# A change to a kernel

A Trainium2 kernel in raw Bass. Each change is traced through the code before it is run; then its result is given, and at the end why.

## The reference

~~~python
import numpy as np
import jax
import jax.numpy as jnp
def _softmax(x, axis=-1):
    return jax.nn.softmax(x, axis=axis)
def _gelu(x):
    return jax.nn.gelu(x, approximate=True)
def _silu(x):
    return jax.nn.silu(x)
def _sigmoid(x):
    return jax.nn.sigmoid(x)
def _layernorm(x, axis=-1, eps=1e-05):
    m = jnp.mean(x, axis=axis, keepdims=True)
    v = jnp.var(x, axis=axis, keepdims=True)
    return (x - m) / jnp.sqrt(v + eps)
def _scatter_add(tgt, idx, src, axis=0):
    return tgt.at[idx].add(src)
def _segment_sum(src, seg, n):
    return jax.ops.segment_sum(src, seg, n)
kernel_name = 'mk_adj_preln_d1_adj_r2_4ea8b2'
def setup_inputs(seed: int=0):
    np.random.seed(seed)
    _w = jnp.asarray
    def _rec_inputs():
        import jax
        import jax.numpy as jnp
        _gk = jax.random.key(seed)
        x = -0.0002928 + 1 * jax.random.normal(jax.random.fold_in(_gk, 1), (8192, 128), jnp.float32)
        _w = (1.0 + jnp.arange(8192, dtype=jnp.float32)) ** (-0.5)
        _w = _w / _w.mean()
        _pij = jnp.clip(0.000488281 * _w[:, None] * _w[None, :], 0.0, 1.0)
        _a = jax.random.uniform(jax.random.fold_in(_gk, 2), (8192, 8192)) < _pij
        _a = jnp.logical_or(_a, jnp.eye(8192, dtype=bool))
        _af = _a.astype(jnp.float32)
        _af = _af * jax.random.uniform(jax.random.fold_in(_gk, 3), (8192, 8192), jnp.float32, 0.05, 1)
        adj = _af
        return (x, adj)
    x, adj = _rec_inputs()
    def _L0_gnn_setup():
        import jax, jax.numpy as jnp
        import numpy as np
        N, D_IN, D_OUT = (8192, 128, 128)
        key = jax.random.key(seed)
        k1, k2, k3, k4 = jax.random.split(key, 4)
        x = jax.random.normal(k1, (N, D_IN), dtype=jnp.float32)
        adj = jax.random.uniform(k2, (N, N), dtype=jnp.float32)
        W = jax.random.normal(k3, (D_IN, D_OUT), dtype=jnp.float32) / np.sqrt(D_IN)
        b = jax.random.normal(k4, (D_OUT,), dtype=jnp.float32) * 0.01
        return {'x': x, 'adj': adj, 'W': W, 'b': b}
    _L0_gnn_all = _L0_gnn_setup()
    _L0_gnn_in = {k: v for k, v in _L0_gnn_all.items() if k in ('W', 'b')}
    del _L0_gnn_all
    return {'x': x, 'adj': adj, 'L0_gnn_W': _L0_gnn_in['W'], 'L0_gnn_b': _L0_gnn_in['b']}
def reference(x, adj, L0_gnn_W, L0_gnn_b):
    import jax
    import jax.numpy as jnp
    def _L0_gnn_ref(x, adj, W, b):
        import jax, jax.numpy as jnp
        import numpy as np
        N, D_IN, D_OUT = (8192, 128, 128)
        support = jnp.matmul(x, W)
        out = jnp.matmul(adj, support) + b
        return jax.nn.relu(out)
    h = jnp.maximum(_layernorm(x, axis=-1), 0.0)
    x = x + _L0_gnn_ref(h, adj, L0_gnn_W, L0_gnn_b)
    return x
_drawn_inputs = setup_inputs
def setup_inputs(seed=0):
    import zlib
    import numpy as np
    out = dict(_drawn_inputs(seed))
    spreads = {}
    factors = {'L0_gnn_b': 8.0}
    for name, (base, spread) in spreads.items():
        noise = np.random.default_rng([zlib.crc32(name.encode()), seed]).standard_normal(out[name].shape)
        drawn = base * np.exp(spread * noise) if base else spread * noise
        out[name] = jnp.asarray(drawn.astype(out[name].dtype))
    for name, factor in factors.items():
        out[name] = (out[name] * factor).astype(out[name].dtype)
    return out
~~~

## The kernel

This version passes the check below. Lines that stand in the diff are not repeated here, as marked.

~~~python
# ... lines 1 to 3 stand in the diff
P = 128
BANK = 512
N = 8192
TILES = N // P
COL_BLOCKS = N // BANK
PSUM_BANKS = 8
WIDTHS = [6, 2, 6, 2]
DEPTHS = [1, 3, 1, 3]
FIRST_BLOCK = [0, 6, 8, 14]
FIRST_BANK = [0, 6, 0, 6]
STEPS = [-(-TILES // d) for d in DEPTHS]
FIRST_STEP = [sum(STEPS[:g]) for g in range(len(WIDTHS))]
ALL_STEPS = sum(STEPS)
# ... lines 17 to 24 stand in the diff
PROJECT_AFTER, RELU_AFTER, STORE_AFTER = 1, 4, 9
OUT_SLOTS = 2
EPS = 1e-5
ALU = mybir.AluOpType
ACT = mybir.ActivationFunctionType
AXIS = mybir.AxisListType
F32 = mybir.dt.float32
F32R = mybir.dt.float32r
def group_of(t):
    return max(g for g in range(len(WIDTHS)) if FIRST_STEP[g] <= t)
# ... lines 35 to 40 stand in the diff
    for g in range(len(WIDTHS) - 1):
        for c in range(WIDTHS[g]):
            if FIRST_STEP[g + 1] + DRAIN_AT[c] + after == t:
                return FIRST_BLOCK[g] + c
    return None
# ... lines 46 to 52 stand in the diff
        def sem(name):
            return ctx.enter_context(nc.semaphore(name))
        raw = sb("raw", [P, RAW_SLOTS, WIDEST])
        high = sb("high", [P, HIGH_SLOTS, WIDEST], F32R)
        low = sb("low", [P, LOW_SLOTS, WIDEST], F32R)
        h_high = sb("h_high", [P, TILES, P], F32R)
        h_low = sb("h_low", [P, TILES, P], F32R)
        x_sb = sb("x_sb", [P, X_SLOTS, BANK])
        z_sb = sb("z_sb", [P, Z_SLOTS, BANK])
        squares = sb("squares", [P, 4, P])
        neg_sum = sb("neg_sum", [P, TILES])
        neg_mean = sb("neg_mean", [P, TILES])
        sum_squares = sb("sum_squares", [P, TILES])
# ... lines 66 to 71 stand in the diff
        bias = sb("bias", [P, 1])
        sum_high = sb("sum_high", [P, OUT_SLOTS, BANK], F32R)
# ... lines 74 to 87 stand in the diff
        var_ready = sem("var_ready")
        rstd_ready = sem("rstd_ready")
        z_ready = sem("z_ready")
        h_high_ready = sem("h_high_ready")
# ... lines 92 to 101 stand in the diff
        products_done = sem("products_done")
        closing_products = sem("closing_products")
        sum_high_ready = sem("sum_high_ready")
        sum_low_ready = sem("sum_low_ready")
        projected = sem("projected")
        relu_ready = sem("relu_ready")
        output_ready = sem("output_ready")
        stored = [sem(f"stored{s}") for s in range(X_SLOTS)]
        block = ctx.enter_context(nc.Block())
# ... lines 111 to 169 stand in the diff
                n = drained_at(t, STORE_AFTER)
                if n is not None:
                    store(n)
            for t in range(ALL_STEPS, ALL_STEPS + STORE_AFTER):
                n = drained_at(t, STORE_AFTER)
                if n is not None:
                    store(n)
            for n in range(FIRST_BLOCK[-1], COL_BLOCKS):
                load_residual(n)
            for n in range(FIRST_BLOCK[-1], COL_BLOCKS):
                store(n)
            for s in range(X_SLOTS):
                sp.wait_ge(stored[s], 16 * (COL_BLOCKS // X_SLOTS))
        @block.gpsimd
        def _(pool):
            nc.gpsimd.memset(minus_half[:, :], -0.5).then_inc(constants_ready, 1)
            pool.wait_ge(constants_ready, 1)
            for j, (first, end) in enumerate(BATCHES):
# ... lines 188 to 196 stand in the diff
                                            x_sb[:, x_slot(j), cols],
                                            neg_mean[:, t:t + 1], rstd[:, t:t + 1],
                                            ALU.add, ALU.mult).then_inc(z_ready, 1)
# ... lines 200 to 226 stand in the diff
                nc.scalar.activation(sum_high[:, n % OUT_SLOTS, :], banks[:, bank_of(n), :],
                                     ACT.Copy).then_inc(sum_high_ready, 1)
            def relu(n):
                act.wait_ge(projected, n + 1)
                if n >= OUT_SLOTS:
# ... lines 232 to 275 stand in the diff
                    sum_to_high(n)
                n = drained_at(t, RELU_AFTER)
                if n is not None:
                    relu(n)
            for c in range(WIDTHS[-1]):
                act.wait_ge(closing_products, c + 1)
                sum_to_high(FIRST_BLOCK[-1] + c)
            for c in range(WIDTHS[-1]):
                relu(FIRST_BLOCK[-1] + c)
        @block.vector
# ... lines 286 to 324 stand in the diff
                                        sum_high[:, n % OUT_SLOTS, :].bitcast(F32),
                                        ALU.subtract).then_inc(sum_low_ready, 1)
            def add_x(n):
                dve.wait_ge(relu_ready, n + 1)
# ... lines 329 to 377 stand in the diff
                n = drained_at(t, RELU_AFTER)
                if n is not None:
                    add_x(n)
            for c in range(WIDTHS[-1]):
                sum_to_low(FIRST_BLOCK[-1] + c)
            for c in range(WIDTHS[-1]):
                add_x(FIRST_BLOCK[-1] + c)
        @block.tensor
        def _(pe):
            def product(t, c, k, h, tile, slot, start=False, stop=False):
                g = group_of(t)
                at = (c * depth_of(t) + k) * BANK
# ... lines 390 to 401 stand in the diff
                if n == 0:
                    pe.wait_ge(W_low_ready, 1)
                pe.wait_ge(sum_low_ready, n + 1)
                nc.tensor.matmul(out, W_high[:, :], sum_high[:, slot, :], start=True, stop=False)
# ... lines 406 to 446 stand in the diff
                    project(n)
# ... lines 448 to 458 stand in the diff
            for c in range(WIDTHS[g]):
                project(FIRST_BLOCK[g] + c)
def kernel(x, adj, L0_gnn_W, L0_gnn_b):
    import numpy as np
    import concourse.bacc as bacc
# ... lines 464 to 486 stand in the diff
~~~

## The check

Each version is built for the chip and then run in the instruction-level simulator with its race detector on. The run must end, and the outputs must be finite and agree with the reference within bounds. A version can fail by a data race, a semaphore race, a deadlock, NaN or inf, wrong values, a read of memory that it has not written, or a refusal by the build. The simulator fills memory that was never written with NaN and refuses most reads of bytes that still belong to an earlier tile.

## Change 1, to the kernel above

~~~diff
--- before.py
+++ after.py
@@ -1,3 +1,4 @@
+import itertools
 from contextlib import ExitStack
 import concourse.bass as bass
 from concourse import mybir
@@ -17,8 +18,9 @@
 LAST = ALL_STEPS - 1
 RAW_SLOTS, HIGH_SLOTS, LOW_SLOTS = 4, 3, 2
 WIDEST = max(w * d for w, d in zip(WIDTHS, DEPTHS)) * BANK
-OPENING = [1, 1, 2, 2]
 BATCHES = [(0, 1), (1, 4)] + [(t, t + 4) for t in range(4, TILES, 4)]
+EARLY = 4
+WARMING = 8
 X_SLOTS = 4
 Z_SLOTS = 2
 DRAIN_AT = [3, 6, 8, 11, 13, 16]
@@ -35,6 +37,46 @@
 def depth_of(t):
     g = group_of(t)
     return min(DEPTHS[g], TILES - (t - FIRST_STEP[g]) * DEPTHS[g])
+def split_of(t):
+    if t == 0:
+        return [1, 1, 2, 2]
+    if t < 6:
+        return [2, 2, 2]
+    if t < 32:
+        return [3, 3]
+    g = group_of(t)
+    return [1] * WIDTHS[g] if t == LAST else [WIDTHS[g]]
+def blocks_of(t, i):
+    start = sum(split_of(t)[:i])
+    return range(start, start + split_of(t)[i])
+def columns_of(t, i):
+    blocks = blocks_of(t, i)
+    deep = depth_of(t) * BANK
+    return slice(blocks[0] * deep, (blocks[-1] + 1) * deep)
+HALVED_BEFORE = [0, 0]
+def halved(t, i=None):
+    while len(HALVED_BEFORE) <= t:
+        HALVED_BEFORE.append(HALVED_BEFORE[-1] + len(split_of(len(HALVED_BEFORE) - 1)))
+    return HALVED_BEFORE[t] + (len(split_of(t)) if i is None else i + 1)
+def landed(t, i):
+    return 16 * len([s for s in range(t % RAW_SLOTS, t + 1, RAW_SLOTS) if i < len(split_of(s))])
+def squares_at(t):
+    if t in (2, 3):
+        return 3, range(8 + (t - 2) * 2, 10 + (t - 2) * 2)
+    j = t // 4 + 3
+    if t >= 4 and t % 4 in (1, 2) and j < len(BATCHES):
+        at = BATCHES[j][0] + (t % 4 - 1) * 2
+        return j, range(at, at + 2)
+    return None
+def mean_at(t):
+    j = 3 if t == 1 else t // 4 + 3 if t >= 4 and t % 4 == 0 else None
+    return j if j is not None and j < len(BATCHES) else None
+def variance_at(t):
+    j = 3 if t == 3 else t // 4 + 3 if t >= 4 and t % 4 == 2 else None
+    return j if j is not None and j < len(BATCHES) else None
+def rectified_at(t):
+    j = t // 4 + 2 if t % 4 == 2 else None
+    return j if j is not None and j < len(BATCHES) else None
 def x_slot(j):
     return max(j - 1, 0) % X_SLOTS
 def drained_at(t, after):
@@ -46,7 +88,7 @@
 def bank_of(n):
     g = max(g for g in range(len(WIDTHS)) if FIRST_BLOCK[g] <= n)
     return FIRST_BANK[g] + n - FIRST_BLOCK[g]
-def gnn_layer(nc, x_rows, x_blocks, adj_groups, W, b, out_blocks):
+def gnn_layer(nc, x_batches, x_blocks, adj_piece, W, b, out_blocks):
     with ExitStack() as ctx:
         def sb(name, shape, dt=F32):
             return ctx.enter_context(nc.sbuf_tensor(name, shape, dt))
@@ -66,6 +108,10 @@
         var_eps = sb("var_eps", [P, TILES])
         minus_half = sb("minus_half", [P, TILES])
         rstd = sb("rstd", [P, TILES])
+        warm = sb("warm", [P, P])
+        h_first = sb("h_first", [P, P])
+        stats = sb("stats", [P, 5, 6])
+        moments = sb("moments", [P, 5, 2])
         W_sb = sb("W_sb", [P, P])
         W_high = sb("W_high", [P, P], F32R)
         W_low = sb("W_low", [P, P], F32R)
@@ -74,14 +120,20 @@
         sum_low = sb("sum_low", [P, OUT_SLOTS, BANK], F32R)
         relu_out = sb("relu_out", [P, OUT_SLOTS, BANK])
         banks = ctx.enter_context(nc.psum_tensor("banks", [P, PSUM_BANKS, BANK], F32))
-        raw_landed = [sem(f"raw_landed{s}") for s in range(RAW_SLOTS)]
-        opening_landed = [sem(f"opening_landed{i}") for i in range(len(OPENING))]
-        closing_landed = [sem(f"closing_landed{c}") for c in range(WIDTHS[-1])]
+        raw_landed = [[sem(f"raw_landed{s}_{i}") for i in range(4 if s == 0 else 3)] for s in range(RAW_SLOTS)]
         x_landed = [sem(f"x_landed{s}") for s in range(X_SLOTS)]
         x_first_landed = sem("x_first_landed")
         res_landed = [sem(f"res_landed{s}") for s in range(X_SLOTS)]
         params_landed = sem("params_landed")
         constants_ready = sem("constants_ready")
+        warm_ready = sem("warm_ready")
+        stats_ready = sem("stats_ready")
+        moments_ready = sem("moments_ready")
+        centre_ready = sem("centre_ready")
+        centred = sem("centred")
+        h_first_ready = sem("h_first_ready")
+        early_high = sem("early_high")
+        early_low = sem("early_low")
         summed = sem("summed")
         mean_ready = sem("mean_ready")
         squared = sem("squared")
@@ -92,10 +144,6 @@
         h_low_ready = sem("h_low_ready")
         W_high_ready = sem("W_high_ready")
         W_low_ready = sem("W_low_ready")
-        opening_high = sem("opening_high")
-        opening_low = sem("opening_low")
-        closing_high = sem("closing_high")
-        closing_low = sem("closing_low")
         high_ready = sem("high_ready")
         low_ready = sem("low_ready")
         high_used = sem("high_used")
@@ -111,59 +159,45 @@
         def columns(t):
             g = group_of(t)
             return WIDTHS[g] * depth_of(t) * BANK
-        def landed(t):
-            return 16 * len([s for s in range(1, t + 1) if s % RAW_SLOTS == t % RAW_SLOTS])
         def x_landed_count(j):
             return 16 * len([i for i in range(1, j + 1) if x_slot(i) == x_slot(j)])
         @block.sync
         def _(sp):
             def load_x(j):
-                if j > X_SLOTS:
-                    sp.wait_ge(z_ready, BATCHES[j - X_SLOTS][1])
-                first, end = BATCHES[j]
-                at = first % 4
-                into = x_sb[:, x_slot(j), at * P:(at + end - first) * P]
-                sp.dma_start(into, x_rows[:, first * P:end * P]) \
-                  .then_inc(x_first_landed if j == 0 else x_landed[x_slot(j)], 16)
+                if j == 5:
+                    sp.wait_ge(centred, EARLY)
+                    sp.wait_ge(squared, BATCHES[1][1] - BATCHES[1][0])
+                if j > 5:
+                    sp.wait_ge(z_ready, BATCHES[j - X_SLOTS][1] - EARLY)
+                sp.dma_start(x_sb[:, x_slot(j), :], x_batches[j]).then_inc(x_landed[x_slot(j)], 16)
+            def load_piece(t, i):
+                sp.dma_start(raw[:, t % RAW_SLOTS, columns_of(t, i)], adj_piece(t, i)) \
+                  .then_inc(raw_landed[t % RAW_SLOTS][i], 16)
             def load_residual(n):
                 if n < X_SLOTS:
-                    sp.wait_ge(z_ready, TILES)
+                    sp.wait_ge(z_ready, TILES - EARLY)
                 else:
                     sp.wait_ge(stored[n % X_SLOTS], 16 * (n // X_SLOTS))
                 sp.dma_start(x_sb[:, n % X_SLOTS, :], x_blocks[n]).then_inc(res_landed[n % X_SLOTS], 16)
             def store(n):
                 sp.wait_ge(output_ready, n + 1)
                 sp.dma_start(out_blocks[n], x_sb[:, n % X_SLOTS, :]).then_inc(stored[n % X_SLOTS], 16)
-            load_x(0)
-            start = 0
-            for i, width in enumerate(OPENING):
-                cols = slice(start * BANK, (start + width) * BANK)
-                sp.dma_start(raw[:, 0, cols], adj_groups[0][0][:, cols]).then_inc(opening_landed[i], 16)
-                start += width
-                if i == 0:
-                    load_x(1)
-                if i == 1:
-                    load_x(2)
-                if i == 2:
-                    load_x(3)
-            sp.dma_start(W_sb[:, :], W).then_inc(params_landed, 16)
-            sp.dma_start(bias[:, :], b).then_inc(params_landed, 16)
+            for i in range(len(split_of(0))):
+                load_piece(0, i)
             for t in range(1, ALL_STEPS):
-                g = group_of(t)
-                s = t - FIRST_STEP[g]
-                if g == 0 and s % 4 == 1 and s // 4 + 4 < len(BATCHES):
-                    load_x(s // 4 + 4)
-                if t >= RAW_SLOTS:
-                    sp.wait_ge(low_ready, t - RAW_SLOTS + 1)
-                if t == LAST:
-                    half = columns(t) // WIDTHS[g]
-                    for c in range(WIDTHS[g]):
-                        cols = slice(c * half, (c + 1) * half)
-                        sp.dma_start(raw[:, t % RAW_SLOTS, cols], adj_groups[g][s][:, cols]) \
-                          .then_inc(closing_landed[c], 16)
-                else:
-                    sp.dma_start(raw[:, t % RAW_SLOTS, 0:columns(t)], adj_groups[g][s]) \
-                      .then_inc(raw_landed[t % RAW_SLOTS], 16)
+                if t in (2, 3):
+                    load_x(t + 1)
+                if t >= 4 and t % 4 == 1 and t // 4 + 4 < len(BATCHES):
+                    load_x(t // 4 + 4)
+                if t == RAW_SLOTS:
+                    sp.wait_ge(products_done, 1)
+                if t > RAW_SLOTS:
+                    sp.wait_ge(low_ready, halved(t - RAW_SLOTS))
+                for i in range(len(split_of(t))):
+                    load_piece(t, i)
+                if t == 7:
+                    sp.dma_start(W_sb[:, :], W).then_inc(params_landed, 16)
+                    sp.dma_start(bias[:, :], b).then_inc(params_landed, 16)
                 n = drained_at(t, 0)
                 if n is not None:
                     load_residual(n)
@@ -188,9 +222,13 @@
                 pool.wait_ge(var_ready, j + 1)
                 nc.gpsimd.tensor_tensor(rstd[:, first:end], var_eps[:, first:end],
                                         minus_half[:, first:end], ALU.pow).then_inc(rstd_ready, 1)
+                if j < 2:
+                    continue
                 pool.wait_ge(rstd_ready, j + 1)
-                if j >= 3:
-                    pool.wait_ge(h_low_ready, BATCHES[j - Z_SLOTS][1])
+                if j == 3:
+                    pool.wait_ge(early_low, EARLY - 1)
+                if j > 3:
+                    pool.wait_ge(h_low_ready, BATCHES[j - Z_SLOTS][1] - EARLY)
                 for t in range(first, end):
                     cols = slice(t % 4 * P, t % 4 * P + P)
                     nc.gpsimd.tensor_scalar(z_sb[:, x_slot(j) % Z_SLOTS, cols],
@@ -200,27 +238,21 @@
         @block.scalar
         def _(act):
             def square(j, tiles):
-                act.wait_ge(mean_ready, j + 1)
+                act.wait_ge(mean_ready, 1 if j == 1 else j - 1)
                 for t in tiles:
                     cols = slice(t % 4 * P, t % 4 * P + P)
-                    if t >= 4:
-                        act.wait_ge(squared, t - 3)
-                    nc.scalar.activation(squares[:, t % 4, :], x_sb[:, x_slot(j), cols], ACT.Square,
+                    before = t - 1 if j == 1 else t - 5
+                    if before >= 4:
+                        act.wait_ge(squared, before - 3)
+                    nc.scalar.activation(squares[:, before % 4, :], x_sb[:, x_slot(j), cols], ACT.Square,
                                          bias=neg_mean[:, t:t + 1],
                                          accum_out=sum_squares[:, t:t + 1]).then_inc(squared, 1)
             def rectify(j):
                 first, end = BATCHES[j]
-                act.wait_ge(z_ready, end)
-                at = first % 4
+                act.wait_ge(z_ready, end - EARLY)
                 nc.scalar.activation(h_high[:, first:end, :],
-                                     z_sb[:, x_slot(j) % Z_SLOTS, at * P:(at + end - first) * P]
-                                     .rearrange("p (t d) -> p t d", d=P),
+                                     z_sb[:, x_slot(j) % Z_SLOTS, :].rearrange("p (t d) -> p t d", d=P),
                                      ACT.Relu).then_inc(h_high_ready, 1)
-            def opening(i):
-                start = sum(OPENING[:i])
-                cols = slice(start * BANK, (start + OPENING[i]) * BANK)
-                act.wait_ge(opening_landed[i], 16)
-                nc.scalar.activation(high[:, 0, cols], raw[:, 0, cols], ACT.Copy).then_inc(opening_high, 1)
             def sum_to_high(n):
                 if n >= OUT_SLOTS:
                     act.wait_ge(projected, n - OUT_SLOTS + 1)
@@ -232,44 +264,26 @@
                     act.wait_ge(output_ready, n - OUT_SLOTS + 1)
                 nc.scalar.activation(relu_out[:, n % OUT_SLOTS, :], banks[:, bank_of(n), :], ACT.Relu,
                                      bias=bias[:, 0:1]).then_inc(relu_ready, 1)
-            square(0, range(0, 1))
-            opening(0)
-            rectify(0)
-            opening(1)
+            act.dma_start(x_sb[:, 0, 0:P], x_batches[0]).then_inc(x_first_landed, 16)
+            act.dma_start(x_sb[:, 0, P:BANK], x_batches[1]).then_inc(x_landed[0], 16)
+            act.dma_start(x_sb[:, 1, :], x_batches[2]).then_inc(x_landed[1], 16)
             square(1, range(1, 4))
-            opening(2)
-            rectify(1)
-            opening(3)
-            act.wait_ge(params_landed, 32)
-            nc.scalar.activation(W_high[:, :], W_sb[:, :], ACT.Copy).then_inc(W_high_ready, 1)
-            square(2, range(4, 8))
             for t in range(1, ALL_STEPS):
-                g = group_of(t)
-                s = t - FIRST_STEP[g]
-                if t >= HIGH_SLOTS:
-                    act.wait_ge(low_ready, t - HIGH_SLOTS + 1)
-                    act.wait_ge(high_used, t - HIGH_SLOTS + 1)
-                if t == LAST:
-                    half = columns(t) // WIDTHS[g]
-                    for c in range(WIDTHS[g]):
-                        cols = slice(c * half, (c + 1) * half)
-                        act.wait_ge(closing_landed[c], 16)
-                        nc.scalar.activation(high[:, t % HIGH_SLOTS, cols], raw[:, t % RAW_SLOTS, cols],
-                                             ACT.Copy).then_inc(closing_high, 1)
-                else:
-                    act.wait_ge(raw_landed[t % RAW_SLOTS], landed(t))
-                    nc.scalar.activation(high[:, t % HIGH_SLOTS, 0:columns(t)],
-                                         raw[:, t % RAW_SLOTS, 0:columns(t)],
+                if t > HIGH_SLOTS:
+                    act.wait_ge(low_ready, halved(t - HIGH_SLOTS))
+                    act.wait_ge(high_used, t - HIGH_SLOTS)
+                for i in range(len(split_of(t))):
+                    cols = columns_of(t, i)
+                    act.wait_ge(raw_landed[t % RAW_SLOTS][i], landed(t, i))
+                    nc.scalar.activation(high[:, t % HIGH_SLOTS, cols], raw[:, t % RAW_SLOTS, cols],
                                          ACT.Copy).then_inc(high_ready, 1)
-                if g == 0:
-                    j = t // 4 + 3
-                    if t % 4 == 1 and j < len(BATCHES):
-                        square(j, range(BATCHES[j][0], BATCHES[j][0] + 2))
-                    if t % 4 == 2:
-                        if j < len(BATCHES):
-                            square(j, range(BATCHES[j][0] + 2, BATCHES[j][1]))
-                        if j - 1 < len(BATCHES):
-                            rectify(j - 1)
+                if squares_at(t) is not None:
+                    square(*squares_at(t))
+                if rectified_at(t) is not None:
+                    rectify(rectified_at(t))
+                if t == 9:
+                    act.wait_ge(params_landed, 32)
+                    nc.scalar.activation(W_high[:, :], W_sb[:, :], ACT.Copy).then_inc(W_high_ready, 1)
                 n = drained_at(t, 0)
                 if n is not None:
                     act.wait_ge(products_done, FIRST_STEP[group_of(t)])
@@ -286,39 +300,52 @@
         def _(dve):
             def mean(j):
                 first, end = BATCHES[j]
+                order = 1 if j == 1 else j - 1
                 at = first % 4
-                if j == 0:
-                    dve.wait_ge(x_first_landed, 16)
-                else:
-                    dve.wait_ge(x_landed[x_slot(j)], x_landed_count(j))
+                dve.wait_ge(x_landed[x_slot(j)], x_landed_count(j))
                 nc.vector.tensor_reduce(neg_sum[:, first:end],
                                         x_sb[:, x_slot(j), at * P:(at + end - first) * P]
                                         .rearrange("p (t d) -> p t d", d=P),
                                         AXIS.X, ALU.add, negate=True).then_inc(summed, 1)
-                dve.wait_ge(summed, j + 1)
+                dve.wait_ge(summed, order)
                 nc.vector.tensor_scalar(neg_mean[:, first:end], neg_sum[:, first:end], 1.0 / P, None,
                                         ALU.mult).then_inc(mean_ready, 1)
             def variance(j):
                 first, end = BATCHES[j]
-                dve.wait_ge(squared, end)
+                dve.wait_ge(squared, end - 1 if j == 1 else end - 5)
                 nc.vector.tensor_scalar(var_eps[:, first:end], sum_squares[:, first:end], 1.0 / P, EPS,
                                         ALU.mult, ALU.add).then_inc(var_ready, 1)
+            def statistics(at, t, j):
+                cols = slice(t % 4 * P, t % 4 * P + P)
+                nc.vector.bn_stats(stats[:, at, :], x_sb[:, x_slot(j), cols]).then_inc(stats_ready, 1)
+            def aggregate(at):
+                nc.vector.bn_aggr(moments[:, at, :], stats[:, at, :]).then_inc(moments_ready, 1)
+            def var_and_mean(at, first, end):
+                here = slice(at, at + end - first)
+                nc.vector.tensor_scalar(var_eps[:, first:end], moments[:, here, 1], EPS, None,
+                                        ALU.add).then_inc(var_ready, 1)
+                nc.vector.tensor_scalar(neg_mean[:, first:end], moments[:, here, 0], -1.0, None,
+                                        ALU.mult).then_inc(centre_ready, 1)
+            def centre(t):
+                cols = slice(t % 4 * P, t % 4 * P + P)
+                nc.vector.tensor_scalar(z_sb[:, 0, cols], x_sb[:, 0, cols], neg_mean[:, t:t + 1], 0.0,
+                                        ALU.add, ALU.max).then_inc(centred, 1)
+            def early_halves(t):
+                cols = slice(t % 4 * P, t % 4 * P + P)
+                nc.vector.tensor_scalar(h_high[:, t, :], z_sb[:, 0, cols], rstd[:, t:t + 1], None,
+                                        ALU.mult).then_inc(early_high, 1)
+                dve.wait_ge(early_high, t)
+                nc.vector.scalar_tensor_tensor(h_low[:, t, :], z_sb[:, 0, cols], rstd[:, t:t + 1],
+                                               h_high[:, t, :].bitcast(F32),
+                                               ALU.mult, ALU.subtract).then_inc(early_low, 1)
             def rectified_low(j):
                 first, end = BATCHES[j]
-                at = first % 4
-                dve.wait_ge(h_high_ready, j + 1)
+                dve.wait_ge(h_high_ready, j - 1)
                 nc.vector.scalar_tensor_tensor(h_low[:, first:end, :],
-                                               z_sb[:, x_slot(j) % Z_SLOTS, at * P:(at + end - first) * P]
+                                               z_sb[:, x_slot(j) % Z_SLOTS, :]
                                                .rearrange("p (t d) -> p t d", d=P),
                                                0.0, h_high[:, first:end, :].bitcast(F32),
                                                ALU.max, ALU.subtract).then_inc(h_low_ready, end - first)
-            def opening(i):
-                start = sum(OPENING[:i])
-                cols = slice(start * BANK, (start + OPENING[i]) * BANK)
-                dve.wait_ge(opening_high, i + 1)
-                last = nc.vector.tensor_tensor(low[:, 0, cols], raw[:, 0, cols],
-                                               high[:, 0, cols].bitcast(F32), ALU.subtract)
-                last.then_inc(opening_low if i < len(OPENING) - 1 else low_ready, 1)
             def sum_to_low(n):
                 dve.wait_ge(sum_high_ready, n + 1)
                 nc.vector.tensor_tensor(sum_low[:, n % OUT_SLOTS, :], banks[:, bank_of(n), :],
@@ -329,49 +356,62 @@
                 dve.wait_ge(res_landed[n % X_SLOTS], 16 * (n // X_SLOTS + 1))
                 nc.vector.tensor_tensor(x_sb[:, n % X_SLOTS, :], x_sb[:, n % X_SLOTS, :],
                                         relu_out[:, n % OUT_SLOTS, :], ALU.add).then_inc(output_ready, 1)
-            mean(0)
-            variance(0)
-            rectified_low(0)
-            opening(0)
+            nc.vector.memset(warm[:, :], 0.0).then_inc(warm_ready, 1)
+            dve.wait_ge(x_first_landed, 16)
+            statistics(0, 0, 0)
+            dve.wait_ge(stats_ready, 1)
+            aggregate(0)
+            dve.wait_ge(moments_ready, 1)
+            var_and_mean(0, 0, 1)
+            dve.wait_ge(centre_ready, 1)
+            centre(0)
+            dve.wait_ge(centred, 1)
+            dve.wait_ge(rstd_ready, 1)
+            nc.vector.tensor_scalar(h_first[:, :], z_sb[:, 0, 0:P], rstd[:, 0:1], None,
+                                    ALU.mult).then_inc(h_first_ready, 1)
             mean(1)
-            opening(1)
+            dve.wait_ge(mean_ready, 1)
+            for t in range(1, 4):
+                centre(t)
+            dve.wait_ge(x_landed[1], 16)
+            for t in range(4, 8):
+                statistics(t - 3, t, 2)
             variance(1)
-            mean(2)
-            opening(2)
-            rectified_low(1)
-            opening(3)
-            variance(2)
-            mean(3)
-            dve.wait_ge(W_high_ready, 1)
-            nc.vector.tensor_tensor(W_low[:, :], W_sb[:, :], W_high[:, :].bitcast(F32),
-                                    ALU.subtract).then_inc(W_low_ready, 1)
+            dve.wait_ge(stats_ready, 5)
+            for t in range(4, 8):
+                aggregate(t - 3)
+            dve.wait_ge(moments_ready, 5)
+            var_and_mean(1, 4, 8)
+            dve.wait_ge(centred, EARLY)
+            dve.wait_ge(rstd_ready, 2)
+            for t in range(1, 4):
+                early_halves(t)
             for t in range(1, ALL_STEPS):
-                g = group_of(t)
                 if t >= LOW_SLOTS:
                     dve.wait_ge(products_done, t - LOW_SLOTS + 1)
-                if t == LAST:
-                    half = columns(t) // WIDTHS[g]
-                    for c in range(WIDTHS[g]):
-                        cols = slice(c * half, (c + 1) * half)
-                        dve.wait_ge(closing_high, c + 1)
-                        nc.vector.tensor_tensor(low[:, t % LOW_SLOTS, cols], raw[:, t % RAW_SLOTS, cols],
-                                                high[:, t % HIGH_SLOTS, cols].bitcast(F32),
-                                                ALU.subtract).then_inc(closing_low, 1)
-                else:
-                    dve.wait_ge(high_ready, t)
-                    nc.vector.tensor_tensor(low[:, t % LOW_SLOTS, 0:columns(t)],
-                                            raw[:, t % RAW_SLOTS, 0:columns(t)],
-                                            high[:, t % HIGH_SLOTS, 0:columns(t)].bitcast(F32),
+                for i in range(len(split_of(t))):
+                    cols = columns_of(t, i)
+                    dve.wait_ge(high_ready, halved(t, i))
+                    nc.vector.tensor_tensor(low[:, t % LOW_SLOTS, cols], raw[:, t % RAW_SLOTS, cols],
+                                            high[:, t % HIGH_SLOTS, cols].bitcast(F32),
                                             ALU.subtract).then_inc(low_ready, 1)
-                if g == 0:
-                    j = t // 4 + 3
-                    if t % 4 == 0 and j < len(BATCHES):
-                        mean(j)
-                    if t % 4 == 2:
-                        if j < len(BATCHES):
-                            variance(j)
-                        if j - 1 < len(BATCHES):
-                            rectified_low(j - 1)
+                if mean_at(t) is not None:
+                    mean(mean_at(t))
+                if variance_at(t) is not None:
+                    variance(variance_at(t))
+                if rectified_at(t) is not None:
+                    rectified_low(rectified_at(t))
+                if t == 9:
+                    dve.wait_ge(h_first_ready, 1)
+                    nc.vector.tensor_scalar(h_high[:, 0, :], h_first[:, :], 1.0, None,
+                                            ALU.mult).then_inc(early_high, 1)
+                    dve.wait_ge(early_high, EARLY)
+                    nc.vector.tensor_tensor(h_low[:, 0, :], h_first[:, :], h_high[:, 0, :].bitcast(F32),
+                                            ALU.subtract).then_inc(early_low, 1)
+                if t == 13:
+                    dve.wait_ge(W_high_ready, 1)
+                    nc.vector.tensor_tensor(W_low[:, :], W_sb[:, :], W_high[:, :].bitcast(F32),
+                                            ALU.subtract).then_inc(W_low_ready, 1)
                 n = drained_at(t, 0)
                 if n is not None:
                     sum_to_low(n)
@@ -390,12 +430,18 @@
                 return nc.tensor.matmul(banks[:, FIRST_BANK[g] + c, :],
                                         h[:, (t - FIRST_STEP[g]) * DEPTHS[g] + k, :],
                                         tile[:, slot, at:at + BANK], start=start, stop=stop)
-            def h_is_there(t, sem_of, counts_tiles):
-                if group_of(t) > 0:
-                    return
-                j = max(j for j in range(len(BATCHES)) if BATCHES[j][0] <= t)
-                if t == BATCHES[j][0]:
-                    pe.wait_ge(sem_of, BATCHES[j][1] if counts_tiles else j + 1)
+            def high_is_there(t):
+                if t < EARLY:
+                    pe.wait_ge(early_high, t)
+                elif t < TILES and t % 4 == 0:
+                    pe.wait_ge(h_high_ready, t // 4)
+            def low_is_there(t):
+                if t < EARLY:
+                    pe.wait_ge(early_low, t)
+                elif t < TILES and t % 4 == 0:
+                    pe.wait_ge(h_low_ready, t)
+                elif t == TILES:
+                    pe.wait_ge(early_low, EARLY)
             def project(n):
                 slot = n % OUT_SLOTS
                 out = banks[:, bank_of(n), :]
@@ -406,41 +452,43 @@
                 nc.tensor.matmul(out, W_low[:, :], sum_high[:, slot, :], start=False, stop=False)
                 nc.tensor.matmul(out, W_high[:, :], sum_low[:, slot, :], start=False, stop=True) \
                   .then_inc(projected, 1)
-            h_is_there(0, h_high_ready, False)
-            for i in range(len(OPENING)):
-                pe.wait_ge(opening_high, i + 1)
-                if i == 0:
-                    pe.wait_ge(h_low_ready, 1)
-                for c in range(sum(OPENING[:i]), sum(OPENING[:i + 1])):
-                    product(0, c, 0, h_high, high, 0, start=True)
-                    last = product(0, c, 0, h_low, high, 0)
-            last.then_inc(high_used, 1)
-            for i in range(len(OPENING)):
-                if i < len(OPENING) - 1:
-                    pe.wait_ge(opening_low, i + 1)
-                else:
-                    pe.wait_ge(low_ready, 1)
-                for c in range(sum(OPENING[:i]), sum(OPENING[:i + 1])):
-                    last = product(0, c, 0, h_high, low, 0)
+            pe.wait_ge(warm_ready, 1)
+            for _ in range(WARMING):
+                nc.tensor.matmul(banks[:, PSUM_BANKS - 1, 0:P], warm[:, :], warm[:, :], start=True, stop=True)
+            pe.wait_ge(h_first_ready, 1)
+            for i in range(len(split_of(0))):
+                pe.wait_ge(raw_landed[0][i], 16)
+                for c in blocks_of(0, i):
+                    last = nc.tensor.matmul(banks[:, FIRST_BANK[0] + c, :], h_first[:, :],
+                                            raw[:, 0, c * BANK:(c + 1) * BANK], start=True, stop=False)
             last.then_inc(products_done, 1)
             for t in range(1, LAST):
                 g = group_of(t)
                 s = t - FIRST_STEP[g]
-                order = [(c, k) for k in range(depth_of(t)) for c in range(WIDTHS[g])]
                 opens, closes = s == 0, s == STEPS[g] - 1
-                pe.wait_ge(high_ready, t)
-                h_is_there(t, h_high_ready, False)
+                depths = range(depth_of(t))
+                pieces = range(len(split_of(t)))
                 if opens and g >= 2:
                     pe.wait_ge(relu_ready, FIRST_BLOCK[g - 1])
-                for c, k in order:
-                    product(t, c, k, h_high, high, t % HIGH_SLOTS, start=opens and k == 0)
-                h_is_there(t, h_low_ready, True)
-                for c, k in order:
-                    last = product(t, c, k, h_low, high, t % HIGH_SLOTS)
+                for i in pieces:
+                    pe.wait_ge(high_ready, halved(t, i))
+                    if i == 0:
+                        high_is_there(t)
+                    for k in depths:
+                        for c in blocks_of(t, i):
+                            product(t, c, k, h_high, high, t % HIGH_SLOTS, start=opens and k == 0)
+                    if i == 0:
+                        low_is_there(t)
+                    for k in depths:
+                        for c in blocks_of(t, i):
+                            last = product(t, c, k, h_low, high, t % HIGH_SLOTS)
                 last.then_inc(high_used, 1)
-                pe.wait_ge(low_ready, t + 1)
-                for c, k in order:
-                    last = product(t, c, k, h_high, low, t % LOW_SLOTS, stop=closes and k == depth_of(t) - 1)
+                for i in pieces:
+                    pe.wait_ge(low_ready, halved(t, i))
+                    for k in depths:
+                        for c in blocks_of(t, i):
+                            last = product(t, c, k, h_high, low, t % LOW_SLOTS,
+                                           stop=closes and k == depth_of(t) - 1)
                 last.then_inc(products_done, 1)
                 n = drained_at(t, PROJECT_AFTER)
                 if n is not None:
@@ -448,11 +496,11 @@
             t = LAST
             g = group_of(t)
             for c in range(WIDTHS[g]):
-                pe.wait_ge(closing_high, c + 1)
+                pe.wait_ge(high_ready, halved(t, c))
                 for k in range(depth_of(t)):
                     product(t, c, k, h_high, high, t % HIGH_SLOTS)
                     product(t, c, k, h_low, high, t % HIGH_SLOTS)
-                pe.wait_ge(closing_low, c + 1)
+                pe.wait_ge(low_ready, halved(t, c))
                 for k in range(depth_of(t)):
                     last = product(t, c, k, h_high, low, t % LOW_SLOTS, stop=k == depth_of(t) - 1)
                 last.then_inc(closing_products, 1)
@@ -464,23 +512,32 @@
     from concourse.bass_utils import run_bass_kernel_spmd
     nc = bacc.Bacc("TRN2", target_bir_lowering=False, num_devices=1)
     x, adj = np.asarray(x), np.asarray(adj)
+    tiles = x.reshape(TILES, P, P).transpose(1, 0, 2)
     arrays = {
-        "x_rows": np.ascontiguousarray(x.reshape(TILES, P, P).transpose(1, 0, 2)).reshape(P, TILES * P),
         "x_blocks": np.ascontiguousarray(x.T.reshape(P, COL_BLOCKS, BANK).transpose(1, 0, 2)),
         "W": np.ascontiguousarray(L0_gnn_W),
         "b": np.ascontiguousarray(L0_gnn_b).reshape(P, 1),
     }
-    for g, (first, width, depth) in enumerate(zip(FIRST_BLOCK, WIDTHS, DEPTHS)):
-        rows = adj[first * BANK:(first + width) * BANK].reshape(width, BANK, TILES, P)
-        for part, k0, k1, deep in (("", 0, TILES // depth * depth, depth), ("_end", TILES // depth * depth, TILES, 1)):
-            if k1 > k0:
-                tiles = rows[:, :, k0:k1].reshape(width, BANK, (k1 - k0) // deep, deep, P)
-                arrays[f"adj{g}{part}"] = np.ascontiguousarray(tiles.transpose(2, 4, 0, 3, 1)) \
-                    .reshape((k1 - k0) // deep, P, width * deep * BANK)
+    for j, (first, end) in enumerate(BATCHES):
+        arrays[f"x{j}"] = np.ascontiguousarray(tiles[:, first:end]).reshape(P, (end - first) * P)
+    of = {}
+    runs = [list(run) for _, run in itertools.groupby(range(ALL_STEPS),
+                                                      lambda t: (group_of(t), depth_of(t), split_of(t)))]
+    for run in runs:
+        g, deep = group_of(run[0]), depth_of(run[0])
+        k0 = (run[0] - FIRST_STEP[g]) * DEPTHS[g]
+        rows = adj[FIRST_BLOCK[g] * BANK:(FIRST_BLOCK[g] + WIDTHS[g]) * BANK, k0 * P:(k0 + len(run) * deep) * P]
+        rows = rows.reshape(WIDTHS[g], BANK, len(run), deep, P)
+        for i in range(len(split_of(run[0]))):
+            name = f"adj{run[0]}_{i}"
+            blocks = blocks_of(run[0], i)
+            part = rows[blocks[0]:blocks[-1] + 1].transpose(2, 4, 0, 3, 1)
+            arrays[name] = np.ascontiguousarray(part).reshape(len(run), P, len(blocks) * deep * BANK)
+            for at, t in enumerate(run):
+                of[t, i] = name, at
     ap = {name: nc.dram_tensor(name, a.shape, F32, kind="ExternalInput").ap() for name, a in arrays.items()}
     out = nc.dram_tensor("out_blocks", (COL_BLOCKS, P, BANK), F32, kind="ExternalOutput").ap()
-    adj_groups = [[ap[f"adj{g}{part}"][s] for part in ("", "_end") if f"adj{g}{part}" in arrays
-                   for s in range(arrays[f"adj{g}{part}"].shape[0])] for g in range(len(WIDTHS))]
-    gnn_layer(nc, ap["x_rows"], ap["x_blocks"], adj_groups, ap["W"], ap["b"], out)
+    gnn_layer(nc, [ap[f"x{j}"] for j in range(len(BATCHES))], ap["x_blocks"],
+              lambda t, i: ap[of[t, i][0]][of[t, i][1]], ap["W"], ap["b"], out)
     result = run_bass_kernel_spmd(nc, [arrays], core_ids=[0]).results[0]["out_blocks"]
     return np.ascontiguousarray(result.transpose(0, 2, 1)).reshape(N, P)
~~~

### Trace

1. The diff in order.
   - Constants: `OPENING` goes; `EARLY = 4` and `WARMING = 8` arrive.
   - Helpers: `split_of`, `blocks_of`, `columns_of`, `halved`, `landed`, `squares_at`, `mean_at`, `variance_at`, `rectified_at`.
   - Buffers `warm`, `h_first`, `stats`, `moments`; semaphores `raw_landed[s][i]` and nine others; the opening and closing semaphores go.
   - SP: pieces of `raw`, x batches 3 and up, parameters at t=7.
   - Pool: z only for batches j ≥ 2.
   - ACT: three x loads, squares by schedule, `high` by pieces.
   - DVE: `bn_stats` for tiles 0 and 4 to 7, `centre`, `early_halves`, `low` by pieces.
   - PE: warming matmuls in bank 7, step 0 from `h_first` and `raw`, pieces after that.
   - Host: arrays per run of steps.

2. Space. `raw`, `high` and `low` take 9 × 12288 = 110592 bytes per partition, `h_high` and `h_low` 65536, `x_sb` 8192, `z_sb` 4096, `squares` 2048, and `sum_high`, `sum_low` and `relu_out` 12288. Six statistics arrays take 1536, W three times 1536, bias 4. The new buffers add 512+512+120+40 = 1184. The sum is 207012, against about 208 KiB. It fits.

3. Are the counts of pieces right? `HALVED_BEFORE = [0, 0]` leaves step 0 out. `halved(1)` = 3, `halved(2)` = 6, `halved(5)` = 15, `halved(6)` = 17. ACT adds one `high_ready` per piece and DVE one `low_ready`, both from t=1. At t=4, `landed(4, 0)` counts s=0 and 4, so 32; slot 0 has four semaphores, and piece 3 is used once. The last step, 171, has depth 1 and split [1, 1], matching the closing loop. The counts agree.

4. Can `raw` or `high` be overwritten early? Step 4 into raw slot 0 waits `products_done` 1, after the PE's reads in step 0. Step 5 waits `low_ready` 3, which is all of step 1. Step 4 into high slot 1 waits `low_ready` 3 and `high_used` 1, with step 1 the first increment. `low` at t=2 waits `products_done` 1; step 0 used no `low`, and t=3 waits 2, which includes step 1. Each reuse has a wait.

5. Host layout: step 85 has depth min(3, 64-63) = 1 and its own run with k0 = 63. The transpose gives run, P, block, depth, column, and `product` indexes `(c * depth + k) * BANK`. These match. Warming writes bank 7 columns 0:128 with finite zeros, and group 1 later opens that bank with `start=True`. The Trainium skill's PSUM page says such a start clears the bank's bits and overwrites. PE order covers the pair.

6. Does h exist when the PE reads it? At t=1 `early_high` 1 covers tile 1. At t=4 `h_high_ready` 1 comes from `rectify(2)` in ACT step 2; at t=8, 2 comes from step 6; at t=60, 15 comes from step 58. Tile 0 is first read from `h_high` at t=64, but its write is in DVE step 9 and step 63's `low_ready` wait lies later on DVE. `h_low` tile 0 has `early_low` 4 at t=64. No forward wait in this chain closes a cycle.

7. The x slots. Batch 5 into slot 0 waits `centred` 4 and `squared` 3, covering tiles 0 to 3. Batch 6 into slot 1 waits `z_ready` 4, batch 2's four z writes. Residuals wait 60 = 15 × 4. Squares: tiles 1 to 3 give 1 to 3, and tiles 8 to 11 reach 7, which `variance(3)` waits as `end - 5`. These hold.

8. Who orders `neg_mean` for the batches? Tile 0: `var_and_mean(0, 0, 1)`, then `dve.wait_ge(centre_ready, 1)` before `centre(0)`. Tiles 1 to 3: `mean(1)` and `mean_ready` 1, before `centre` and the squares. From batch 3 on, the mean precedes the squares, which precede `squared`, `variance` and `var_ready`, so Pool's wait on `var_ready` also covers `neg_mean`.

9. Batch 2 is different. `var_and_mean(1, 4, 8)` issues two instructions on DVE:
   `nc.vector.tensor_scalar(var_eps[:, first:end], ...).then_inc(var_ready, 1)` and then
   `nc.vector.tensor_scalar(neg_mean[:, first:end], ...).then_inc(centre_ready, 1)`.
   The first takes `var_ready` to 3 (batch 0 gave 1, `variance(1)` gave 2). The second is the only writer of `neg_mean[:, 4:8]`, and it comes after that increment.

10. What does Pool wait for at j=2? `pool.wait_ge(var_ready, 3)`, the pow, `pool.wait_ge(rstd_ready, 3)`. Neither `j == 3` nor `j > 3` holds. Then `nc.gpsimd.tensor_scalar(z_sb[:, 1, cols], x_sb[:, 1, cols], neg_mean[:, t:t + 1], rstd[:, t:t + 1], ...)` for t = 4 to 7. `rstd_ready` is Pool's own count. `centre_ready` is waited only in `dve.wait_ge(centre_ready, 1)`; nothing waits for 2. The Pool loop's lines from its header to the z instruction are all printed.

11. Could another edge close it? The earlier Pool waits, `var_ready` 1 and 2, lie before this DVE write. `early_low` 3 comes later on DVE, but only j=3 waits it. The Trainium skill's overview page says that engines run in parallel and synchronize only through semaphores. DVE's own queue order therefore says nothing to Pool about an instruction after the increment. The write of `neg_mean[:, 4:8]` on DVE and its read on Pool are unordered, although the pow in between may in time leave the write done first.

12. Remaining places. z slot 0 for j=3 waits `early_low` 3, after the readers of tiles 1 to 3, with tile 0's read earlier on DVE. z slot 1 for j=4 waits `h_low_ready` 4. `W_low` is made in step 13, before the first projection at t ≥ 64. `bn_stats` on 128 columns gives six numbers, and the mean and variance fields are read as 0 and 1. Nothing else stands open.

13. Forecast: the missing edge exists on every schedule and is met early, at Pool's first z instruction. A detector that follows semaphore edges should report `neg_mean[:, 4:8]` as a data race; values would probably be right if only timing were observed. Pieces, deadlock and space give no rival fault.

Verdict before the run: it fails with a data race (chance of passing: 8 in 100).

### Result

The version failed with a data race.

~~~text
RaceCondition: Single-core race (core 0)
READ(neg_mean) without proper synchronization with prior op WRITE(neg_mean) which is DVE instruction #23, but this READ is only synchronized with DVE instructions through #22.
Prior Instruction I-1717 : DVE TensorScalarPtr out=[dt.float32@neg_mean_set+4:[[64, 128], [1, 4]]] in=[dt.float32@moments_set+2:[[10, 128], [2, 4]], -1] op0=AluOpType.mult reverse0=False op1=AluOpType.bypass reverse1=False apply_transpose=False is_tensor_scalar_addr=False is_scalar_tensor_tensor=False is_tensor_tensor_scan=False negate_second_output=False  update:S[centre_ready]++1
Current Instruction I-540 :  PL TensorScalarPtr wait:S[rstd_ready]>=3 out=[dt.float32@z_sb_set+512:[[1024, 128], [1, 128]]] in=[dt.float32@x_sb_set+512:[[2048, 128], [1, 128]], dt.float32@neg_mean_set+4:[[64, 128], [1, 1]], dt.float32@rstd_set+4:[[64, 128], [1, 1]]] op0=AluOpType.add reverse0=False op1=AluOpType.mult reverse1=False apply_transpose=False is_tensor_scalar_addr=False is_scalar_tensor_tensor=False is_tensor_tensor_scan=False negate_second_output=False  update:S[z_ready]++1
~~~

## Trying a fix

Steps 9 to 11 found it: DVE #23 is the `centre_ready` increment to 2, and Pool's z instruction, reading `neg_mean_set+4` behind `rstd_ready` 3, is covered only through #22. Pool needs `centre_ready` 2 at j=2, the only Pool z batch whose mean follows its variance.

~~~diff
--- before.py
+++ after.py
@@ -226,4 +226,6 @@
                     continue
                 pool.wait_ge(rstd_ready, j + 1)
+                if j == 2:
+                    pool.wait_ge(centre_ready, 2)
                 if j == 3:
                     pool.wait_ge(early_low, EARLY - 1)
~~~

Only the two calls of `var_and_mean` raise `centre_ready`, so 2 means that `neg_mean[:, 4:8]` is written. DVE issues that write directly after the `var_ready` increment, with no wait between, so Pool's new wait closes no cycle. No increment or buffer is added. Later batches stay behind `mean` through the squares and `var_ready`. The remaining risk is a second fault after this early stop, in the new pieces, the statistics or the numerics. Chance of passing: 86 in 100.

The patched version passed the check.

The run confirms that waiting for `centre_ready` 2 removes the race, and that no second fault lay behind it in the simulator; the patched version was not run on a chip. The patch cures the fault: it adds the one missing edge, before Pool's first z instruction, and keeps every part of the change. Pool gives up only the overlap of that instruction with the `neg_mean[:, 4:8]` write. The printed code shows no other place to mend.

## Why change 1 failed

The deciding rule is the Trainium skill's overview page: engines run in parallel and synchronize only through semaphores, so unsynchronized access is a real hazard. Before the change, `mean` wrote `neg_mean` first, ACT's squares waited for `mean_ready`, and `variance` waited for `squared` before raising `var_ready`. After the change, batch 2's `var_ready` increment comes before its `neg_mean` write, so on a chip Pool could read bytes of `neg_mean[:, 4:8]` that DVE has not yet written. The pow in between may leave the write done first, but nothing orders it, and no chip run is shown here.

The trace in hindsight. Steps 9 to 11 decided it and hold. Step 11's "only j=3 waits it" holds among Pool's batches, which is what the step is about; the PE also waits `early_low` 3, in `low_is_there` at t=3. That gives Pool no edge before the read, so the finding stands. Step 1 is false in "nine others": besides `raw_landed[s][i]` the diff adds eight semaphores, `warm_ready`, `stats_ready`, `moments_ready`, `centre_ready`, `centred`, `h_first_ready`, `early_high` and `early_low`; nothing later rests on that count. The space sum 207012 and the counts 3, 15, 17 and 32 recount correctly. The patched version's pass settles, for the simulator, the doubts about pieces, slots and h readiness in steps 3 to 7, and `bn_stats` in step 12.

To carry over. When a change replaces a producer chain, check which instruction carries the increment that another engine waits on: if one helper writes two buffers with two instructions, a wait on the first instruction's increment does not by itself cover the second buffer.
